# A change to a kernel

A Trainium2 kernel in raw Bass. Each change is traced through the code before it is run; then its result is given, and at the end why.

## The inputs

From the reference program:

~~~python
kernel_name = 'mk_decoder_postln_d1_seqx_r4_8f1ff5'
~~~

The reference program's inputs, by name, type and shape:

~~~text
x: float32 [32, 256, 256]
ctx_1024: float32 [32, 256, 256]
mask_BxS2_bk1: bool [32, 256]
L0_attn_ln1_w: float32 [4, 256]
L0_attn_conv_w: float32 [4, 256, 4]
L0_attn_conv_b: float32 [4, 256]
L0_attn_wi: float32 [4, 4, 64, 64]
L0_attn_wf: float32 [4, 4, 64, 64]
L0_attn_wz: float32 [4, 4, 64, 64]
L0_attn_wo: float32 [4, 4, 64, 64]
L0_attn_rker: float32 [4, 4, 64, 4, 64]
L0_attn_cell_b: float32 [4, 4, 4, 64]
L0_attn_gn_w: float32 [4, 256]
L0_attn_ln2_w: float32 [4, 256]
L0_attn_ff_up: float32 [4, 256, 672]
L0_attn_ff_down: float32 [4, 336, 256]
L0_attn_post_w: float32 [256]
L0_xattn_Wq: float32 [256, 1024]
L0_xattn_Wkv: float32 [256, 2048]
L0_xattn_Wo: float32 [1024, 256]
L0_xattn_bo: float32 [256]
L0_ffn_w_gate: float32 [1024, 256]
L0_ffn_w_up: float32 [1024, 256]
L0_ffn_w_down: float32 [256, 1024]
~~~

## The kernel

This version passes the check below. Parts that the changes do not touch are left out, as marked.

~~~python
from contextlib import ExitStack
import concourse.bass as bass
from concourse import mybir
F32 = mybir.dt.float32
F16 = mybir.dt.float16
BF16 = mybir.dt.bfloat16
U8 = mybir.dt.uint8
U32 = mybir.dt.uint32
ACT = mybir.ActivationFunctionType
ALU = mybir.AluOpType
AX_X = mybir.AxisListType.X
P = 128
B, S, D = 32, 256, 256
LAYERS, DH, TAPS, UP = 4, 64, 4, 336
HEADS = D // DH
HALF = D // P
GATES = 4
# ... lines 18 to 26 left out
XRING, NRING, MRING, ORING = 6, 4, 4, 4
# ... lines 28 to 41 left out
SLOTS = 2
QT = S // P
SHARED = 8
def carried(nc, ctx, a):
    def sb(name, shape, dt=F32):
        return ctx.enter_context(nc.sbuf_tensor(name, shape, dt))
    k = {"gate": sb("gate", [P, QT, FF]), "hidden": sb("hidden_f32", [P, QT, FF]), "scores": sb("scores", [P, SHARED, 2 * S]),
         "sums": sb("exps_of_both_halves", [P, SHARED, S]), "x": sb("x_tokens", [P, SLOTS, QT, D]),
         "context": sb("context_features", [P, SLOTS, HALF, S]), "ff": sb("ff_raw", [P, 3, HALF * FF]),
         "post": sb("post_scale", [P, D]), "bo": sb("bo", [P, D]), "mask": sb("mask_words", [P, KT * B // 4], U32),
         "loaded": ctx.enter_context(nc.semaphore("weights2_loaded")),
         "batch_loaded": [ctx.enter_context(nc.semaphore(f"batch_loaded{i}")) for i in range(SLOTS)]}
    def flat(t):
        return t.rearrange("p a n -> p (a n)")
    pieces = [(k["mask"][:], a["mask"]), (k["post"][:], a["post"].broadcast_to([P, D])), (k["bo"][:], a["bo"].broadcast_to([P, D]))]
    for n in range(HALF):
        for c in range(0, INNER, 512):
            at = n * INNER + c
            pieces.append((flat(k["gate"][:])[:, at:at + 512], a["wq"][:, n, c:c + 512]))
# ... lines 61 to 68 left out
    for i in range(SLOTS):
# ... lines 70 to 80 left out
def slstm(nc, ctx, a, x4, pieces):
# ... lines 82 to 85 left out
    bank = ctx.enter_context(nc.psum_tensor("banks", [P, 8, 512], F32))
    UPG, UPV, FD, CV = 4, 5, 6, 7
    wg = sb("gate_weights", [P, LAYERS, HALF, GATES, DH])
    rk = sb("recurrent_weights", [P, LAYERS, HALF, GATES, DH])
# ... lines 90 to 98 left out
    BIAS = 2 * 512
# ... lines 100 to 104 left out
    bias = sb("bias_parts", [P, BIAS], F16)
# ... lines 106 to 124 left out
    sf = sb("softplus_of_minus_f", [P, D])
    dl = sb("minus_decay_logit", [P, D])
    spb = sb("growth_logs", [P, D])
    sp = sb("growth", [P, D])
    td = sb("tanh_half_d", [P, D])
    stat2, stat1 = sb("bn_stats_ln2", [P, 6]), sb("bn_stats_ln1", [P, 6])
    moments = sb("moments", [P, 18])
    head_stat, mv2, mv1 = moments[:, 0:12].rearrange("p (n k) -> p n k", k=6), moments[:, 13:15], moments[:, 16:18]
# ... lines 133 to 137 left out
    xm = sb("after_cell", [P, MRING, D])
# ... lines 139 to 142 left out
    xnt = sb("normed_features", [P, NRING, HALF, P])
# ... lines 144 to 150 left out
    xnt_ready, xmt_ready, ht_ready, hidt_ready = (sem("normed_transposed"), sem("after_cell_transposed"), sem("h_transposed"),
# ... lines 152 to 154 left out
    xnt_copied, xmt_copied, ht_copied, hidt_copied = (sem("normed_copied"), sem("after_cell_copied"), sem("h_copied"),
                                                      sem("hidden_copied"))
    growth_exp, growth_log, f_exp, f_log = sem("growth_exp"), sem("growth_log"), sem("f_exp"), sem("f_log")
    log_rstd_done, rstd_done = sem("log_rstd_done"), sem("rstd_done")
    z_done, td_done, o_done, gelu_done, ct_done = (sem("tanh_z_done"), sem("tanh_d_done"), sem("tanh_o_done"),
                                                  sem("gelu_done"), sem("tanh_conv_done"))
    hid_done, grown, ls_done, v_done, sf_done, d_ready = (sem("hid_done"), sem("growth_done"), sem("normaliser_done"),
                                                         sem("minus_i_done"), sem("softplus_done"), sem("decay_ready"))
    gn_stat, ln2_stat, ln2_mv, ln1_stat, ln1_mv = [sem(n) for n in (
        "gn_stat", "ln2_stat", "ln2_mean_var", "ln1_stat", "ln1_mean_var")]
    yn_done, xm_done, xn_done, cell_added, cell_scaled, ratio_done, h_done, xs_done, xo_done = [sem(n) for n in (
# ... lines 166 to 170 left out
    def gates_of(j):
        q = 2 * (j % 2)
        return bank[:, q:q + 2, :].rearrange("p r (n g d) -> p r n g d", n=HALF, g=GATES)
    def gate(j, g):
        return gates_of(j).rearrange("p r n g d -> p (r n) g d")[:, :, g, :]
# ... lines 176 to 178 left out
    def reach(engine, semaphore, count):
        if count > 0:
            engine.wait_ge(semaphore, count)
# ... lines 182 to 185 left out
    def heads(ap):
        return ap.rearrange("p (h d) -> p h d", h=HEADS)
# ... lines 188 to 191 left out
    with nc.Block() as block:
        @block.sync
        def _(sy):
            for dst, src in ((wg, a["gate_w"]), (rk, a["rker"]), (up, a["ff_up"]), (down, a["ff_down"]), (conv_w, a["conv_w"]), (conv_b, a["conv_b"]),
                             (ln1, a["ln1"]), (ln2, a["ln2"]), (gnc, a["gn_w"]), (rows, a["bias"])):
# ... lines 197 to 200 left out
            sy.dma_start(bias[64:64 + 3 * LAYERS, 512:BIAS], bias[0:3 * LAYERS, 512:BIAS]).then_inc(bias_moved, DMA)
# ... lines 202 to 205 left out
            for j in range(STEPS):
                reach(sy, xm_done, j - 1)
                reach(sy, x_loaded, DMA * j)
                sy.dma_start(xr[group(0), (j + 1) % XRING, :], row(a["x"], j + 1)).then_inc(x_loaded, DMA)
                sy.wait_ge(xo_done, j + 1)
                reach(sy, x_moved, DMA * j)
                reach(sy, x_stored, DMA * j)
# ... lines 213 to 221 left out
        def _(pe):
            def transposes(b, at, src, done):
                for n in range(HALF):
                    mm = nc.tensor.transpose(bank[:, b, at + n * P:at + (n + 1) * P], src[:, n * P:(n + 1) * P], ident[:])
                mm.then_inc(done, 1)
            def by_head(j, w, src, g0, g1):
                for n in range(HALF):
                    for l in range(LAYERS):
                        for odd in range(2):
                            r = slice(DH * odd, DH * odd + DH)
                            at = n * GATES * DH
                            mm = nc.tensor.matmul(bank[group(l), 2 * (j % 2) + odd, at + g0 * DH:at + g1 * DH], src[r, n, group(l)],
                                                  w[r, l, n, g0:g1, :].rearrange("p g d -> p (g d)"), start=False, stop=True,
                                                  skip_group_check=True)
                return mm
            def add_bias(j):
                for l in range(LAYERS):
                    for odd in range(2):
                        r = slice(DH * odd, DH * odd + DH)
                        mm = nc.tensor.matmul(bank[group(l), 2 * (j % 2) + odd, :], pick16[r, group(l)], bias[r, 512 * odd:512 * odd + 512],
                                              start=True, stop=False, skip_group_check=True)
                return mm
# ... lines 244 to 255 left out
                        mm = nc.tensor.matmul(bank[group(l), b, 0:UP], xmt[:, n, group(l)], up[:, l, n, at:at + UP], start=n == 0,
                                              stop=n == HALF - 1, skip_group_check=True)
                return mm
            def feed_down():
                for i in range(UTILES):
                    for l in range(LAYERS):
                        mm = nc.tensor.matmul(bank[group(l), FD, 0:D], hidt[:, i, group(l)], down[:, l, i, :],
                                              start=i == 0, stop=i == UTILES - 1, skip_group_check=True)
                return mm
            def hidden_features(j):
                for i in range(UTILES):
                    mm = nc.tensor.transpose(hidden_of(j)[:, i, :], hid[:, i * UT:(i + 1) * UT], ident[:])
                return mm
            pe.wait_ge(w_step, UP_SCALED)
            for l in range(LAYERS):
                for m in range(2):
                    for n in range(HALF):
                        mm = nc.tensor.matmul(bank[:, 2 * l + m, 0:UP], mean_w[:], up[:, l, n, m * UP:(m + 1) * UP], start=n == 0,
                                              stop=n == HALF - 1)
            mm.then_inc(up_means, 1)
            pe.wait_ge(w_ready, 1)
            pe.wait_ge(const_made, 4)
            pe.wait_ge(bias_moved, 2 * DMA)
# ... lines 279 to 288 stand in the diff
                by_head(j, wg, xst, 0, 2)
# ... lines 290 to 304 stand in the diff
            def copy(dst, src, scale=1.0):
                return nc.scalar.activation(dst, src, ACT.Copy, scale=scale)
            def both(ap):
                return ap.rearrange("p n t -> p (n t)")
            nc.scalar.preload_act_table(ACT.Gelu)
# ... lines 310 to 317 stand in the diff
                nc.scalar.activation(ct[:], part[:, j % 2, 0], ACT.Tanh).then_inc(ct_done, 1)
                reach(act, g_done, j)
                reach(act, rstd_done, j)
                nc.scalar.activation(gl[:], bank[:, UPG, 0:UP], ACT.Gelu, scale=rs2).then_inc(gelu_done, 1)
                nc.scalar.preload_act_table_set(LOG_EXP)
# ... lines 323 to 333 stand in the diff
                nc.scalar.activation(rstd[:], lrs[:], ACT.Exp, scale=-0.5).then_inc(rstd_done, 1)
                act.wait_ge(rec_done, j + 1)
                nc.scalar.activation(heads(fb[:]), gate(j, 1), ACT.Exp).then_inc(f_exp, 1)
                copy(both(xmt[:]), bank[:, CV, D:]).then_inc(xmt_copied, 1)
                act.wait_ge(f_exp, j + 1)
                nc.scalar.activation(fb[:], fb[:], ACT.Ln, bias=1.0).then_inc(f_log, 1)
                nc.scalar.preload_act_table(ACT.Gelu)
            act.wait_ge(f_log, STEPS)
        @block.vector
        def _(dve):
            n = 0
            for buf, val in ((xr, 0.0), (h, 0.0), (half_r, 0.0), (ls, NEVER), (dl, 0.0), (xm, 0.0), (xst, 0.0), (prod, 0.0), (hid, 0.0),
                             (hidt, 0.0), (xnt, 0.0), (xmt, 0.0), (gl, 0.0), (xn, 0.0), (stat2, 0.0), (rstd, 0.0), (eps, EPS), (bias, 0.0), (pick16, 0.0),
                             (mean_w, 1.0 / D), (begun, 0.25 * H_SCALE), (never, 0.0)):
                nc.vector.memset(buf[:], val).then_inc(w_step, 1)
                n += 1
            dve.wait_ge(w_step, n)
            for l in range(LAYERS):
                nc.vector.memset(begun[group(l), 0:LAG * l + LEAD + 1], 0.0).then_inc(w_step, 1)
                nc.vector.memset(never[group(l), 0:LAG * l + LEAD + 1], NEVER).then_inc(w_step, 1)
                n += 2
            nc.vector.bn_stats(stat2[:], xm[:, 0]).then_inc(w_step, 1)
            n += 1
# ... lines 357 to 365 left out
            for l in range(LAYERS):
                for m in range(HALF):
                    w_ = wg[:, l, m, 2:4, :].rearrange("p g d -> p (g d)")
# ... lines 369 to 371 left out
            for w_ in (wg, rk):
# ... lines 373 to 390 left out
            f_ = rows[:, 0:1024].rearrange("p (h g d) -> p h g d", h=HEADS, g=GATES)[:, :, 1, :]
# ... lines 392 to 396 left out
            nc.vector.scalar_tensor_tensor(out=rows_rest[:], in0=rows[:], scalar=ROW_SCALE, in1=rows_hi[:], op0=ALU.mult,
                                           op1=ALU.subtract).then_inc(bias_made, 1)
# ... lines 399 to 401 left out
            nc.vector.tensor_tensor(rows_lo[:], rows_rest[:], rows_mid[:], ALU.subtract).then_inc(bias_made, 1)
            nc.vector.tensor_scalar(bias[0:3 * LAYERS], rows_hi[:], part_of[:, 0:1], None, ALU.mult).then_inc(bias_made, 1)
            dve.wait_ge(bias_made, 7)
            nc.vector.scalar_tensor_tensor(out=bias[0:3 * LAYERS], in0=rows_mid[:], scalar=part_of[:, 1:2], in1=bias[0:3 * LAYERS], op0=ALU.mult,
                                           op1=ALU.add).then_inc(bias_made, 1)
            dve.wait_ge(bias_made, 8)
            nc.vector.scalar_tensor_tensor(out=bias[0:3 * LAYERS], in0=rows_lo[:], scalar=part_of[:, 2:3], in1=bias[0:3 * LAYERS], op0=ALU.mult,
                                           op1=ALU.add).then_inc(bias_made, 1)
            nc.vector.tensor_scalar(pick16[0:3 * LAYERS], pick[:], 1.0 / ROW_SCALE, None, ALU.mult).then_inc(bias_made, 1)
            dve.wait_ge(up_means, 1)
            for l in range(LAYERS):
                for m in range(HALF):
                    w_ = up[:, l, m, :].rearrange("p (k n) -> p k n", k=2)
                    nc.vector.tensor_tensor(w_, w_, bank[:, 2 * l:2 * l + 2, 0:UP], ALU.subtract).then_inc(w_step, 1)
                    n += 1
            dve.wait_ge(w_step, n)
            for b in (UPG, UPV):
                nc.vector.memset(bank[:, b, :], 0.0).then_inc(w_step, 1)
                n += 1
            dve.wait_ge(w_step, n)
            dve.wait_ge(bias_made, 10)
            dve.sem_inc(w_ready, 1)
            dve.wait_ge(first_gates, 1)
# ... lines 425 to 443 stand in the diff
                                                   in0=gates_of(j - 1)[:, :, n, 3, :], scalar=1.0, in1=heads_of(half_r[:], n),
                                                   op0=ALU.add, op1=ALU.mult).then_inc(h_done, 1)
                reach(dve, up_done, j)
                dve.wait_ge(gelu_done, j + 1)
                nc.vector.scalar_tensor_tensor(out=hid[:], in0=bank[:, UPV, 0:UP], scalar=rs2, in1=gl[:], op0=ALU.mult,
                                               op1=ALU.mult).then_inc(hid_done, 1)
# ... lines 450 to 467 stand in the diff
                else:
                    nc.vector.tensor_tensor(heads(ls[:]), heads(sp[:]), gate(j - 1, 0), ALU.add).then_inc(ls_done, 1)
                dve.wait_ge(rstd_done, j + 1)
                nc.vector.tensor_scalar(by_half(xn[:], "r n d"), by_half(xr[:, j % XRING, :], "r n d", False), mv1[:, 0:1], rs1,
                                        ALU.subtract, ALU.mult).then_inc(xn_done, 1)
                dve.wait_ge(cen_ready, j + 1)
                for r in range(2):
                    for n in range(HALF):
                        at = slice(r * P + n * DH, r * P + n * DH + DH)
                        add = nc.vector.scalar_tensor_tensor(out=xm[:, j % MRING, at], in0=bank[:, UPG + r, UP + n * DH:UP + n * DH + DH],
                                                             scalar=rs[:, 2 * n + r:2 * n + r + 1], in1=xr[:, (j - 3) % XRING, at],
                                                             op0=ALU.mult, op1=ALU.add)
                add.then_inc(xm_done, 1)
                dve.wait_ge(f_log, j + 1)
                nc.vector.scalar_tensor_tensor(out=heads(sf[:]), in0=heads(fb[:]), scalar=40.0, in1=gate(j, 1), op0=ALU.min,
# ... lines 483 to 497 stand in the diff
            nc.gpsimd.memset(ones[:], 1.0).then_inc(made, 1)
            nc.gpsimd.memset(onesr[:], 1.0).then_inc(made, 1)
            pool.wait_ge(made, 2)
            nc.gpsimd.affine_select(out=ident[:], in_=ones[:], compare_op=ALU.is_equal, fill=0.0, base=0,
                                    pattern=[[1, P]], channel_multiplier=-1).then_inc(const_made, 1)
            nc.gpsimd.affine_select(out=which[:], in_=onesr[:, 0:3 * LAYERS].rearrange("p (g k) -> p g k", k=3), compare_op=ALU.is_equal, fill=0.0,
                                    base=0, pattern=[[3, LAYERS], [1, 3]], channel_multiplier=-1).then_inc(const_made, 1)
            nc.gpsimd.affine_select(out=pick[:].rearrange("p (g b) -> p g b", b=B), in_=onesr[:].rearrange("p (g b) -> p g b", b=B),
                                    compare_op=ALU.is_ge, fill=0.0, base=0, pattern=[[-3, LAYERS], [0, B]],
                                    channel_multiplier=1).then_inc(const_made, 1)
            pool.wait_ge(const_made, 3)
            nc.gpsimd.affine_select(out=pick[:].rearrange("p (g b) -> p g b", b=B), in_=pick[:].rearrange("p (g b) -> p g b", b=B),
                                    compare_op=ALU.is_ge, fill=0.0, base=2, pattern=[[3, LAYERS], [0, B]],
                                    channel_multiplier=-1).then_inc(const_made, 1)
            pool.wait_ge(w_ready, 1)
            def products(i, n, j):
                return nc.gpsimd.tensor_tensor(prod[:, i:i + n], xnt[:, j % NRING].rearrange("p n t -> p (n t)")[:, None, :].broadcast_to(
                    [P, n, HALF * P]), taps[:, i:i + n].rearrange("p k n l b -> p k (n l b)"), ALU.mult)
            for j in range(STEPS):
                new, old = part[:, j % 2], part[:, (j + 1) % 2]
                reach(pool, xnt_copied, j)
                reach(pool, conv_done, j)
                products(0, 1, j - 1).then_inc(taps_first, 1)
                products(1, 1, j - 1).then_inc(taps_second, 1)
                reach(pool, sum2_done, j)
# ... lines 523 to 530 left out
def attend_and_feed(nc, ctx, a, x4, out, kept):
# ... lines 532 to 535 left out
    SLOTS = 2
    QT = S // P
# ... lines 538 to 544 left out
    bank = ctx.enter_context(nc.psum_tensor("banks2", [P, 8, 512], F32))
# ... lines 546 to 548 left out
    gate, hf, pr, psum, xt, cb, ff_raw, post, bo, mask_words = [kept[n] for n in (
        "gate", "hidden", "scores", "sums", "x", "context", "ff", "post", "bo", "mask")]
# ... lines 551 to 561 left out
    x4t = sb("layers_out", [P, SLOTS, QT, D])
    x1 = sb("x1_tokens", [P, QT, D])
    x1b = sb("x1_plus_bo", [P, SLOTS, QT, D])
    pstat, pmv, plr, prs = (sb("x1_bn_stats", [P, QT, 6]), sb("x1_mean_var", [P, QT, 2]), sb("x1_log_rstd", [P, QT]),
                            sb("x1_rstd", [P, QT]))
    xc_hi = sb("batch_inputs_hi", [P, SLOTS, 2, HALF, S], F16)
    xc_lo = sb("batch_inputs_lo", [P, SLOTS, 2, HALF, S], F16)
# ... lines 569 to 577 left out
    stat = sb("bn_stats", [P, QT, 6])
# ... lines 579 to 592 left out
    res = sb("result", [P, SLOTS, QT, D])
# ... lines 594 to 600 left out
    x1_mom, x1_rst, x1_step, x1_bo_done, x1_turned, x1_hi_done, x1_split = [sem(n) for n in (
        "x1_moments", "x1_rstd_step", "x1_step", "x1_bo_done", "x1_transposed", "x1_hi_done", "x1_split")]
    in_split = sem("inputs_split")
    unit_ready, hi_done, lo_done, v_done = sem("unit_ready"), sem("unit_hi_done"), sem("unit_lo_done"), sem("v_done")
# ... lines 605 to 610 left out
    gu_ready, gate_done, h_done, hquant_step = sem("gu_ready"), sem("gate_done"), sem("h_done"), sem("hquant_step")
    hqt_ready, hqt_done = sem("hqt_ready"), sem("hqt_done")
    down_ready, z_done, zmv_done, zrstd_step, res_done = (sem("down_ready"), sem("z_done"), sem("zmv_done"),
                                                          sem("zrstd_step"), sem("res_done"))
    w_raw = [gate[:].rearrange("p a n -> p (a n)"), hf[:].rearrange("p a n -> p (a n)"),
# ... lines 616 to 630 left out
    QUANT, QUANT_H, X1_OPS, MOMENTS = 9, 12, 6, 8
# ... lines 632 to 635 left out
    with nc.Block() as block:
        @block.sync
        def _(sp):
            def load(n):
                i = n % SLOTS
                if n >= SLOTS:
                    sp.wait_ge(x1_step, X1_OPS * (n - 1))
                    sp.wait_ge(in_split, 2 * (n - 1))
                sp.dma_start(x4t[:, i], token_rows(x4, FIRST, n)).then_inc(in_loaded[i], DMA)
                if n >= SLOTS:
                    sp.dma_start(xt[:, i], token_rows(a["x"], 0, n)).then_inc(in_loaded[i], DMA)
                    sp.dma_start(cb[:, i], a["ctx"][:, :, n]).then_inc(in_loaded[i], DMA)
            def store(f):
                if f > 0:
                    sp.wait_ge(out_stored, f * STORE)
                sp.sem_inc(result_free, 1)
                for tt in range(QT):
                    sp.wait_ge(res_done, f * QT + tt + 1)
                    sp.dma_start(out[f:f + 1, tt * P:(tt + 1) * P, :].rearrange("o t d -> t (o d)"),
                                 res[:, f % SLOTS, tt]).then_inc(out_stored, DMA)
# ... lines 656 to 663 left out
            sp.wait_ge(out_stored, B * STORE)
        @block.gpsimd
        def _(pool):
            def context_split(n):
                i = n % SLOTS
                pool.wait_ge(in_loaded[i], LOADS2 * DMA * (n // SLOTS + 1))
# ... lines 670 to 673 left out
                nc.gpsimd.tensor_tensor(xc_lo[:, i, 1], cb[:, i], xc_hi[:, i, 1], ALU.subtract).then_inc(in_split, 1)
            def residual(n):
                pool.wait_ge(x1_step, X1_OPS * (n + 1))
                if n > 1:
                    pool.wait_ge(xa_done, QT * (n - 1))
                nc.gpsimd.tensor_tensor(x1b[:, n % SLOTS], x1[:], bo[:, None, :].broadcast_to([P, QT, D]), ALU.add).then_inc(x1_bo_done, 1)
# ... lines 680 to 684 left out
            def attended_lo(j, q):
                pool.wait_ge(ot_hi_done, QUADS * j + q + 1)
                nc.gpsimd.tensor_tensor(ot_lo[:, 2 * q:2 * q + 2, :], ot[:, q % 2], ot_hi[:, 2 * q:2 * q + 2, :],
                                        ALU.subtract).then_inc(ot_split, 1)
# ... lines 689 to 715 left out
        def _(pe):
            def unit(j, u):
# ... lines 718 to 724 left out
                if u >= SPLIT + 2:
                    pe.wait_ge(v_done, QUARTERS * j + u - SPLIT - 1)
                elif u >= UBANKS and (j > 0 or u != SPLIT + 1):
                    pe.wait_ge(lo_done, SPLIT * j + u - UBANKS + 1)
                elif j == 0 and u == UBANKS - 1:
                    pe.wait_ge(v_done, QUARTERS)
# ... lines 731 to 737 left out
                if m < 2:
                    for i in range(2):
                        for part, (w_, x_) in enumerate(parts):
                            for h in range(HALF):
                                mm = nc.tensor.matmul(bank[:, b, i * S:(i + 1) * S],
                                                      w_[:, m, h, (2 * n + i) * P:(2 * n + i + 1) * P], x_[:, j % SLOTS, src, h, :],
                                                      start=part == 0 and h == 0, stop=part == 2 and h == HALF - 1)
                else:
                    kt, c = n // 2, n % 2
                    for part, (w_, x_) in enumerate(parts):
                        for h in range(HALF):
                            mm = nc.tensor.matmul(bank[:, b, :], x_[:, j % SLOTS, src, h, kt * P:(kt + 1) * P],
# ... lines 750 to 783 left out
            def attend(j, q, half):
                n = QUADS * j + q
                if half == 0:
                    pe.wait_ge(exp_done, 4 * (n + 1))
                    if q == 0:
                        pe.wait_ge(v_done, QUARTERS * (j + 1))
# ... lines 790 to 794 left out
            def x1_features(n):
                pe.wait_ge(x1_step, X1_OPS * (n + 1))
                if n > 1:
                    pe.wait_ge(h_done, ROUNDS * (n - 1))
# ... lines 799 to 819 left out
            def feed_in(j, r):
# ... lines 821 to 825 left out
                if r == 0 and j > 0:
                    pe.wait_ge(z_done, QT * j)
                for m, read in enumerate((gate_done, h_done)):
# ... lines 829 to 913 left out
        def _(act):
            def exps(j, i):
                act.wait_ge(clip_done, AHEADS * j + i + 1)
                nc.scalar.activation(pr[:, i % RING, :], pr[:, i % RING, :], ACT.Exp, scale=S_SCALE).then_inc(exp_done, 1)
            def rstds(j, var_done, step, src, log, dst):
                act.wait_ge(var_done, 2 * QT * (j + 1))
                nc.scalar.activation(log[:], src[:, :, 1], ACT.Ln, bias=eps[:]).then_inc(step, 1)
                act.wait_ge(step, 2 * j + 1)
                nc.scalar.activation(dst[:], log[:], ACT.Exp, scale=-0.5).then_inc(step, 1)
# ... lines 923 to 927 left out
            def silu(j, r):
                tt, c = r // 2, r % 2
                act.wait_ge(gu_ready, ROUNDS * j + r + 1)
                nc.scalar.activation(gate[:, tt, c * 512:(c + 1) * 512], bank[:, FFB, :], ACT.Silu,
                                     scale=deq[:, tt, 0:1]).then_inc(gate_done, 1)
# ... lines 933 to 937 left out
            def unit_hi(j, u):
# ... lines 939 to 943 left out
                else:
                    kt, c = divmod(u - SPLIT, 2)
                    nc.scalar.activation(v[:, kt, 8 * c:8 * c + 8, :].rearrange("p i d -> p (i d)"), bank[:, unit_bank(u), :],
                                         ACT.Copy).then_inc(v_done, 1)
            def denominators(j, q):
# ... lines 949 to 952 left out
                nc.scalar.activation(den[:, q % 2, :], bank[:, DEN, 0:S], ACT.Ln, scale=W_SCALE).then_inc(den_step, 1)
                act.wait_ge(den_step, 2 * n + 1)
                nc.scalar.activation(den[:, q % 2, :], den[:, q % 2, :], ACT.Exp, scale=-1.0).then_inc(den_step, 1)
# ... lines 956 to 961 left out
            def x1_rstd(n, second):
                act.wait_ge(x1_mom, MOMENTS * n + 2 * QT * (second + 1))
                nc.scalar.activation(plr[:], pmv[:, :, 1], ACT.Ln, bias=eps[:]).then_inc(x1_rst, 1)
                act.wait_ge(x1_rst, 4 * n + 2 * second + 1)
                nc.scalar.activation(prs[:], plr[:], ACT.Exp, scale=-0.5).then_inc(x1_rst, 1)
            def x1_hi(n):
                act.wait_ge(x1_turned, n + 1)
                nc.scalar.activation(xc_hi[:, n % SLOTS, 0].rearrange("p h s -> p (h s)"), bank[:, FFB, :],
# ... lines 970 to 973 left out
            for m in (2, 0):
                nc.scalar.activation(w_hi[:, m].rearrange("p h n -> p (h n)"), w_raw[m], ACT.Copy, scale=W_SCALE).then_inc(w_hi_done, 1)
            def first_copies():
# ... lines 977 to 985 left out
                nc.scalar.activation(wo_hi[:].rearrange("p t n -> p (t n)"), wo_raw, ACT.Copy, scale=W_SCALE).then_inc(wo_split, 1)
# ... lines 987 to 990 left out
            for j in range(B):
                f, later = j - 1, j + 2 if j + 2 < B else None
# ... lines 993 to 1016 left out
                for q in range(QUADS):
                    for i in range(4 * q + 4, 4 * q + 8):
                        if i == 4 * q + 6:
                            if q > 1 and later:
                                x1_rstd(later, q - 2)
# ... lines 1022 to 1043 left out
        def _(dve):
# ... lines 1045 to 1052 left out
            def mean_var(j, src, src_done, done, stat_, mv_):
                for tt in range(QT):
                    dve.wait_ge(src_done, QT * j + tt + 1)
                    nc.vector.bn_stats(stat_[:, tt, :], src[:, tt, :]).then_inc(done, 1)
                for tt in range(QT):
                    dve.wait_ge(done, 2 * QT * j + tt + 1)
                    nc.vector.bn_aggr(mv_[:, tt, :], stat_[:, tt, :]).then_inc(done, 1)
            def normalise(j, dst, src, step, done, mv_, rstd_):
                dve.wait_ge(step, 2 * j + 2)
                for tt in range(QT):
                    nc.vector.tensor_scalar(dst[:, tt, :], src[:, tt, :], mv_[:, tt, 0:1], rstd_[:, tt:tt + 1], ALU.subtract,
# ... lines 1064 to 1077 left out
            def h_max(j, r):
                tt, c = r // 2, r % 2
                dve.wait_ge(h_done, ROUNDS * j + r + 1)
# ... lines 1081 to 1100 left out
            def h_round_up(j, tt):
                round_up(tt, hf, gate, hquant_step, QUANT_H * j + ROUNDS + 3)
            def h_round_down(j, tt):
                round_down(tt, gate, hq, hquant_step, h_quantised(j, tt))
            def unit_lo(j, u):
                hi, lo = unit_parts(u)
                dve.wait_ge(hi_done, SPLIT * j + u + 1)
                nc.vector.tensor_tensor(lo, bank[:, unit_bank(u), :], hi, ALU.subtract).then_inc(lo_done, 1)
            def gated(j, r):
                tt, c = r // 2, r % 2
                dve.wait_ge(gate_done, ROUNDS * j + r + 1)
                nc.vector.scalar_tensor_tensor(out=hf[:, tt, c * 512:(c + 1) * 512], in0=bank[:, FFB + 1, :], scalar=deq[:, tt, 1:2],
                                               in1=gate[:, tt, c * 512:(c + 1) * 512], op0=ALU.mult, op1=ALU.mult).then_inc(h_done, 1)
# ... lines 1114 to 1119 left out
                nc.vector.tensor_tensor(ot[:, q % 2], bank[:, AV, :].rearrange("p (i s) -> p i s", i=2),
                                        den[:, q % 2, None, :].broadcast_to([P, 2, S]), ALU.mult).then_inc(ot_done, 1)
            def last_attended_lo(j):
                q = QUADS - 1
                dve.wait_ge(ot_hi_done, QUADS * j + q + 1)
                dve.wait_ge(ot_split, QUADS * j + q)
                nc.vector.tensor_tensor(ot_lo[:, 2 * q:2 * q + 2, :], ot[:, q % 2], ot_hi[:, 2 * q:2 * q + 2, :],
                                        ALU.subtract).then_inc(ot_split, 1)
            def fed(j):
                for tt in range(QT):
                    dve.wait_ge(down_ready, QT * j + tt + 1)
                    nc.vector.scalar_tensor_tensor(out=z[:, tt, :], in0=bank[:, FFB + tt, 0:D], scalar=deq[:, tt, 2:3],
                                                   in1=x2[:, tt, :], op0=ALU.mult, op1=ALU.add).then_inc(z_done, 1)
                mean_var(j, z, z_done, zmv_done, zstat, zmv)
            def x1_moments(n, second):
                src = (xt if second else x4t)[:, n % SLOTS]
                base = X1_OPS * n + QT
                if not second:
                    dve.wait_ge(in_loaded[n % SLOTS], LOADS2 * DMA * (n // SLOTS + 1))
                for tt in range(QT):
                    if second:
                        dve.wait_ge(x1_step, base + tt + 1)
                    nc.vector.bn_stats(pstat[:, tt, :], src[:, tt, :]).then_inc(x1_mom, 1)
# ... lines 1143 to 1154 stand in the diff
                    nc.vector.scalar_tensor_tensor(out=xt[:, i, tt, :], in0=x4t[:, i, tt, :], scalar=prs[:, tt:tt + 1], in1=xt[:, i, tt, :],
                                                   op0=ALU.mult, op1=ALU.add).then_inc(x1_step, 1)
            def x1_second_norm(n):
                dve.wait_ge(x1_rst, 4 * n + 4)
                if n > 0:
                    dve.wait_ge(x1_bo_done, n)
                    dve.wait_ge(x1_turned, n)
                for tt in range(QT):
                    nc.vector.tensor_scalar(x1[:, tt, :], xt[:, n % SLOTS, tt, :], pmv[:, tt, 0:1], prs[:, tt:tt + 1], ALU.subtract,
                                            ALU.mult).then_inc(x1_step, 1)
            def x1_lo(n):
                i = n % SLOTS
                dve.wait_ge(x1_hi_done, n + 1)
                nc.vector.tensor_tensor(xc_lo[:, i, 0].rearrange("p h s -> p (h s)"), bank[:, FFB, :],
                                        xc_hi[:, i, 0].rearrange("p h s -> p (h s)"), ALU.subtract).then_inc(x1_split, 1)
            nc.vector.memset(ones32[:], 1.0).then_inc(const_step, 1)
            nc.vector.memset(eps[:], EPS).then_inc(const_step, 1)
            dve.wait_ge(const_step, 2)
            dve.sem_inc(consts, 2)
            dve.wait_ge(w_loaded, DMA * kept["loads"])
            def weight_hi(m):
                nc.vector.tensor_scalar(w_hi[:, m].rearrange("p h n -> p (h n)"), w_raw[m], W_SCALE, None, ALU.mult).then_inc(w_split, 1)
            def weight_lo(m):
                nc.vector.scalar_tensor_tensor(out=w_lo[:, m].rearrange("p h n -> p (h n)"), in0=w_raw[m], scalar=W_SCALE,
                                               in1=w_hi[:, m].rearrange("p h n -> p (h n)"), op0=ALU.mult, op1=ALU.subtract).then_inc(w_split, 1)
            def first_lows():
                weight_hi(1)
                dve.wait_ge(w_split, 1)
                weight_lo(1)
                dve.wait_ge(w_hi_done, 1)
                weight_lo(2)
                unit_lo(0, 0)
# ... lines 1187 to 1193 stand in the diff
                weight_lo(0)
                x1_second_norm(0)
                x1_lo(0)
                nc.vector.tensor_scalar(top[:], mask_u8, 2 * CLIP / S_SCALE, -CLIP / S_SCALE, ALU.mult, ALU.add).then_inc(const_step, 1)
                for m in range(3):
                    unit_lo(0, QUARTERS + m)
                    nc.vector.tensor_reduce(ff_part[:, m:m + 1], ff_raw[:, m, :], AX_X, ALU.add, apply_absolute_value=True).then_inc(ff_parts, 1)
                unit_lo(0, SPLIT - 1)
                dve.wait_ge(wo_split, 1)
                nc.vector.scalar_tensor_tensor(out=wo_lo[:].rearrange("p t n -> p (t n)"), in0=wo_raw, scalar=W_SCALE,
                                               in1=wo_hi[:].rearrange("p t n -> p (t n)"), op0=ALU.mult, op1=ALU.subtract).then_inc(wo_split, 1)
                dve.wait_ge(const_step, 3)
# ... lines 1206 to 1212 stand in the diff
                clip(0, 3)
                dve.wait_ge(ff_sums, 1)
                nc.vector.tensor_scalar(ff_mean[:], bank[:, FFB + 1, 0:3], 1.0 / (D * FF), 1e-5, ALU.mult, ALU.max).then_inc(ff_op, 1)
                dve.wait_ge(ff_op, 1)
                nc.vector.tensor_scalar(ff_half[:], ff_mean[:], 0.5, None, ALU.mult).then_inc(ff_op, 1)
                nc.vector.tensor_scalar(ff_minus_half[:], ff_mean[:], -0.5, None, ALU.mult).then_inc(ff_op, 1)
                dve.wait_ge(ff_op, 3)
            def ternary(m):
                dve.wait_ge(ff_below, m + 1)
                nc.vector.scalar_tensor_tensor(out=ff_t[:, m, :], in0=ff_raw[:, m, :], scalar=ff_half[:, m:m + 1], in1=ff_t[:, m, :],
                                               op0=ALU.is_gt, op1=ALU.subtract).then_inc(ff_op, 1)
                if m == 2:
                    dve.wait_ge(ff_op, 6)
                    dve.sem_inc(ff_ready, 1)
            def x_norm(f):
                mean_var(f, xa, xa_done, mv_done, stat, mv)
            def result(f):
                if f > 1:
                    dve.wait_ge(result_free, f)
                normalise(f, res[:, f % SLOTS], z, zrstd_step, res_done, zmv, zrstd)
            for j in range(B):
                f, later = j - 1, j + 2 if j + 2 < B else None
                if j == 0:
# ... lines 1236 to 1257 left out
                        clip(j, i)
                if j > 0:
                    h_max(f, ROUNDS - 1)
                    h_steps(f)
                    h_round_up(f, 0)
                for s_ in range(2 * QUADS):
                    q = s_ // 2
                    if q + 1 < QUADS:
                        clip(j, 2 * s_ + 4)
                        clip(j, 2 * s_ + 5)
                    if s_ % 2 and q + 1 < QUADS:
                        attended(j, q)
                    if s_ == 2 and j + 1 < B:
                        x1_lo(j + 1)
                    if j > 0:
                        if s_ == 0:
                            h_round_down(f, 0)
                        if s_ == 1:
                            h_round_up(f, 1)
                        if s_ == 2:
                            h_round_down(f, 1)
                    if later:
# ... lines 1280 to 1289 stand in the diff
                attended(j, QUADS - 1)
                last_attended_lo(j)
                if j > 0:
                    fed(f)
                dve.wait_ge(att_ready, j + 1)
                dve.wait_ge(x1_bo_done, j + 1)
                for tt in range(QT):
                    nc.vector.scalar_tensor_tensor(out=xa[:, tt, :], in0=bank[:, OUTB, tt * D:(tt + 1) * D], scalar=1.0 / W_SCALE,
                                                   in1=x1b[:, j % SLOTS, tt, :], op0=ALU.mult, op1=ALU.add).then_inc(xa_done, 1)
            f = B - 1
            x_norm(f)
            result(f - 1)
            normalise(f, x2, xa, rstd_step, x2_done, mv, rstd)
            x_scales(f)
            x_steps(f)
            for tt in range(QT):
                x_quantise(f, tt)
            for r in range(ROUNDS):
                gated(f, r)
            for r in range(ROUNDS):
                h_max(f, r)
            h_steps(f)
            h_round_up(f, 0)
# ... lines 1313 to 1317 left out
def kernel(**inputs):
# ... lines 1319 to 1333 left out
    gates = gates.reshape(LAYERS, GATES, 2, HALF, DH, DH).transpose(2, 5, 0, 3, 1, 4).reshape(P, LAYERS, HALF, GATES, DH)
    rker = g["L0_attn_rker"].reshape(LAYERS, 2, HALF, DH, GATES, DH).transpose(1, 3, 0, 2, 4, 5).reshape(P, LAYERS, HALF, GATES, DH)
    cell_b = g["L0_attn_cell_b"]
    arrays = {
# ... lines 1338 to 1341 left out
        "gn_w": np.repeat(g["L0_attn_gn_w"].reshape(LAYERS, 2, HALF, DH).transpose(1, 0, 2, 3), DH, axis=0), "post": np.ascontiguousarray(g["L0_attn_post_w"][None]),
        "conv_w": by_heads(g["L0_attn_conv_w"], TAPS), "conv_b": by_heads(g["L0_attn_conv_b"]), "bias": np.repeat(cell_b.reshape(LAYERS, -1), 3, axis=0),
# ... lines 1344 to 1357 left out
~~~

## The check

Each version is built for the chip and then run in the instruction-level simulator with its race detector on. The run must end, and the outputs must be finite and agree with the reference within bounds. A version can fail by a data race, a semaphore race, a deadlock, NaN or inf, wrong values, a read of memory that it has not written, or a refusal by the build. The simulator fills memory that was never written with NaN and refuses most reads of bytes that still belong to an earlier tile.

## Change 1, to the kernel above

~~~diff
--- before.py
+++ after.py
@@ -279,10 +279,10 @@
             add_bias(0)
             add_bias(1).then_inc(first_gates, 1)
             for j in range(STEPS):
-                transposes(CV, D, xm[:, (j - 1) % MRING], xmt_ready)
                 transposes(CV, 0, xn, xnt_ready)
                 pe.wait_ge(h_done, HALF * (j + 1))
                 transposes(FD, D, h, ht_ready)
+                transposes(CV, D, xm[:, (j - 1) % MRING], xmt_ready)
                 pe.wait_ge(hid_done, j + 1)
                 hidden_features(j - 1).then_inc(hidt_ready, 1)
                 pe.wait_ge(xs_done, j + 1)
@@ -290,15 +290,17 @@
                 pe.wait_ge(ht_copied, j + 1)
                 by_head(j, rk, ht, 0, GATES).then_inc(rec_done, 1)
                 centred().then_inc(cen_ready, 1)
-                pe.wait_ge(ls_done, j + 1)
-                add_bias(j + 1)
-                pe.wait_ge(xnt_copied, j + 1)
-                by_head(j + 1, wg, xnt[:, j % NRING], 2, GATES)
+                pe.wait_ge(hidt_copied, j + 1)
+                pe.wait_ge(grown, j + 1)
                 feed_down().then_inc(down_done, 1)
                 pe.wait_ge(xmt_copied, j + 1)
                 pe.wait_ge(xm_done, j + 1)
                 feed_up(UPG, 0).then_inc(g_done, 1)
                 feed_up(UPV, UP).then_inc(up_done, 1)
+                pe.wait_ge(ls_done, j + 1)
+                add_bias(j + 1)
+                pe.wait_ge(xnt_copied, j + 1)
+                by_head(j + 1, wg, xnt[:, j % NRING], 2, GATES)
             pe.wait_ge(up_done, STEPS)
         @block.scalar
         def _(act):
@@ -310,8 +312,8 @@
             act.wait_ge(first_gates, 1)
             for j in range(STEPS):
                 reach(act, v_done, j)
+                nc.scalar.activation(gate(j - 1, 3), gate(j - 1, 3), ACT.Tanh, scale=0.5).then_inc(o_done, 1)
                 nc.scalar.activation(gate(j - 1, 2), gate(j - 1, 2), ACT.Tanh).then_inc(z_done, 1)
-                nc.scalar.activation(gate(j - 1, 3), gate(j - 1, 3), ACT.Tanh, scale=0.5).then_inc(o_done, 1)
                 reach(act, d_ready, j)
                 nc.scalar.activation(td[:], dl[:], ACT.Tanh, scale=-0.5).then_inc(td_done, 1)
                 act.wait_ge(conv_done, j + 1)
@@ -323,11 +325,14 @@
                 nc.scalar.activation(spb[:], dl[:], ACT.Exp).then_inc(growth_exp, 1)
                 act.wait_ge(ht_ready, j + 1)
                 copy(both(ht[:]), bank[:, FD, D:], 1.0 / H_SCALE).then_inc(ht_copied, 1)
+                act.wait_ge(xmt_ready, j + 1)
+                copy(both(xnt[:, j % NRING]), bank[:, CV, 0:D]).then_inc(xnt_copied, 1)
+                act.wait_ge(growth_exp, j + 1)
+                act.wait_ge(ht_copied, j + 1)
+                nc.scalar.activation(bank[:, FD, D:], spb[:], ACT.Ln, bias=1.0).then_inc(growth_log, 1)
                 act.wait_ge(hidt_ready, j + 1)
                 copy(hidt[:], hidden_of(j - 1)).then_inc(hidt_copied, 1)
-                act.wait_ge(growth_exp, j + 1)
-                nc.scalar.activation(gate(j - 1, 1), heads(spb[:]), ACT.Ln, bias=1.0).then_inc(growth_log, 1)
-                copy(both(xnt[:, j % NRING]), bank[:, CV, 0:D]).then_inc(xnt_copied, 1)
+                act.wait_ge(gn_stat, HALF * (j + 1))
                 act.wait_ge(ln1_mv, j + 1)
                 nc.scalar.activation(lrs[:], variances, ACT.Ln, bias=eps[:]).then_inc(log_rstd_done, 1)
                 act.wait_ge(log_rstd_done, j + 1)
@@ -425,19 +430,19 @@
             dve.wait_ge(first_x, DMA)
             for j in range(STEPS):
                 cell = gate(j - 1, 2)
-                dve.wait_ge(o_done, j + 1)
+                dve.wait_ge(z_done, j + 1)
                 nc.vector.scalar_tensor_tensor(out=cell, in0=heads(half_r[:]), scalar=-2.0 / H_SCALE, in1=cell, op0=ALU.mult,
                                                op1=ALU.add).then_inc(cell_added, 1)
                 dve.wait_ge(cell_added, j + 1)
                 dve.wait_ge(td_done, j + 1)
                 nc.vector.scalar_tensor_tensor(out=cell, in0=heads(td[:]), scalar=1.0, in1=cell, op0=ALU.add,
                                                op1=ALU.mult).then_inc(cell_scaled, 1)
+                reach(dve, ln2_stat, j)
+                nc.vector.bn_aggr(mv2, stat2[:]).then_inc(ln2_mv, 1)
                 dve.wait_ge(cell_scaled, j + 1)
                 nc.vector.scalar_tensor_tensor(out=heads(half_r[:]), in0=cell,
                                                scalar=0.25 * H_SCALE if j >= STARTED else begun[:, j:j + 1],
                                                in1=heads(half_r[:]), op0=ALU.mult, op1=ALU.add).then_inc(ratio_done, 1)
-                reach(dve, ln2_stat, j)
-                nc.vector.bn_aggr(mv2, stat2[:]).then_inc(ln2_mv, 1)
                 dve.wait_ge(ratio_done, j + 1)
                 for n in range(HALF):
                     nc.vector.scalar_tensor_tensor(out=h[:, n * P:(n + 1) * P].rearrange("p (r d) -> p r d", r=2),
@@ -450,18 +455,19 @@
                 dve.wait_ge(ct_done, j + 1)
                 nc.vector.scalar_tensor_tensor(out=xst[:].rearrange("p n t -> p (n t)"), in0=ct[:], scalar=1.0, in1=part[:, j % 2, 0],
                                                op0=ALU.add, op1=ALU.mult).then_inc(xs_done, 1)
-                for n in range(HALF):
-                    dve.wait_ge(h_done, HALF * j + n + 1)
-                    nc.vector.bn_stats(head_stat[:, n, :], h[:, n * P:(n + 1) * P].rearrange("p (r d) -> p d r", r=2)).then_inc(gn_stat, 1)
                 reach(dve, x_moved, DMA * j)
                 reach(dve, x_loaded, DMA * j)
                 nc.vector.bn_stats(stat1[:], xr[:, j % XRING, :]).then_inc(ln1_stat, 1)
                 dve.wait_ge(ln1_stat, j + 1)
                 nc.vector.bn_aggr(mv1, stat1[:]).then_inc(ln1_mv, 1)
+                for n in range(HALF):
+                    dve.wait_ge(h_done, HALF * j + n + 1)
+                    nc.vector.bn_stats(head_stat[:, n, :], h[:, n * P:(n + 1) * P].rearrange("p (r d) -> p d r", r=2)).then_inc(gn_stat, 1)
                 dve.wait_ge(growth_log, j + 1)
-                nc.vector.scalar_tensor_tensor(out=heads(sp[:]), in0=gate(j - 1, 1), scalar=40.0, in1=heads(dl[:]), op0=ALU.min,
+                nc.vector.scalar_tensor_tensor(out=sp[:], in0=bank[:, FD, D:], scalar=40.0, in1=dl[:], op0=ALU.min,
                                                op1=ALU.max).then_inc(grown, 1)
                 dve.wait_ge(grown, j + 1)
+                dve.wait_ge(hidt_copied, j + 1)
                 if j < STARTED:
                     nc.vector.scalar_tensor_tensor(out=heads(ls[:]), in0=heads(sp[:]), scalar=never[:, j:j + 1], in1=gate(j - 1, 0),
                                                    op0=ALU.add, op1=ALU.add).then_inc(ls_done, 1)
@@ -483,15 +489,15 @@
                                                op1=ALU.max).then_inc(sf_done, 1)
                 dve.wait_ge(ls_done, j + 1)
                 nc.vector.tensor_tensor(heads(v[:]), heads(ls[:]), gate(j, 0), ALU.subtract).then_inc(v_done, 1)
-                dve.wait_ge(xm_done, j + 1)
-                nc.vector.bn_stats(stat2[:], xm[:, j % MRING]).then_inc(ln2_stat, 1)
-                dve.wait_ge(v_done, j + 1)
-                nc.vector.scalar_tensor_tensor(out=dl[:], in0=v[:], scalar=-60.0, in1=sf[:], op0=ALU.max,
-                                               op1=ALU.subtract).then_inc(d_ready, 1)
                 dve.wait_ge(down_done, j + 1)
                 reach(dve, x_moved, DMA * (j - ORING + 1))
                 reach(dve, x_stored, DMA * (j - ORING + 1))
                 nc.vector.tensor_tensor(xo[:, j % ORING], bank[:, FD, 0:D], xm[:, (j - 2) % MRING], ALU.add).then_inc(xo_done, 1)
+                dve.wait_ge(v_done, j + 1)
+                nc.vector.scalar_tensor_tensor(out=dl[:], in0=v[:], scalar=-60.0, in1=sf[:], op0=ALU.max,
+                                               op1=ALU.subtract).then_inc(d_ready, 1)
+                dve.wait_ge(xm_done, j + 1)
+                nc.vector.bn_stats(stat2[:], xm[:, j % MRING]).then_inc(ln2_stat, 1)
             dve.wait_ge(xo_done, STEPS)
         @block.gpsimd
         def _(pool):
@@ -1143,12 +1149,13 @@
                 for tt in range(QT):
                     dve.wait_ge(x1_mom, MOMENTS * n + 2 * QT * second + tt + 1)
                     nc.vector.bn_aggr(pmv[:, tt, :], pstat[:, tt, :]).then_inc(x1_mom, 1)
-            def x1_first_norm(n):
+            def x1_centre(n):
+                for tt in range(QT):
+                    dve.wait_ge(x1_mom, MOMENTS * n + QT + tt + 1)
+                    nc.vector.scalar_tensor_tensor(out=x4t[:, n % SLOTS, tt, :], in0=x4t[:, n % SLOTS, tt, :], scalar=pmv[:, tt, 0:1],
+                                                   in1=post[:], op0=ALU.subtract, op1=ALU.mult).then_inc(x1_step, 1)
+            def x1_residual(n):
                 i, base = n % SLOTS, X1_OPS * n
-                for tt in range(QT):
-                    dve.wait_ge(x1_mom, MOMENTS * n + QT + tt + 1)
-                    nc.vector.scalar_tensor_tensor(out=x4t[:, i, tt, :], in0=x4t[:, i, tt, :], scalar=pmv[:, tt, 0:1], in1=post[:],
-                                                   op0=ALU.subtract, op1=ALU.mult).then_inc(x1_step, 1)
                 dve.wait_ge(x1_rst, 4 * n + 2)
                 for tt in range(QT):
                     dve.wait_ge(x1_step, base + tt + 1)
@@ -1187,7 +1194,8 @@
                 unit_lo(0, 1)
                 x1_moments(0, 0)
                 unit_lo(0, 2)
-                x1_first_norm(0)
+                x1_centre(0)
+                x1_residual(0)
                 unit_lo(0, 3)
                 x1_moments(0, 1)
                 dve.wait_ge(w_hi_done, 2)
@@ -1206,7 +1214,8 @@
                 clip(0, 0)
                 clip(0, 1)
                 x1_moments(1, 0)
-                x1_first_norm(1)
+                x1_centre(1)
+                x1_residual(1)
                 x1_moments(1, 1)
                 x1_second_norm(1)
                 clip(0, 2)
@@ -1280,10 +1289,12 @@
                         if s_ == 3:
                             x1_moments(later, 0)
                         if s_ == 4:
-                            x1_first_norm(later)
+                            x1_centre(later)
                         if s_ == 5:
+                            x1_residual(later)
+                        if s_ == 6:
                             x1_moments(later, 1)
-                        if s_ == 6:
+                        if s_ == 7:
                             x1_second_norm(later)
                     if j == 0 and s_ in (3, 5, 7):
                         ternary(s_ // 2 - 1)
~~~

### Trace

**1. The diff, in order.**
- PE head: `transposes(CV, D, xm…)` moves behind the xn and h transposes.
- PE tail: `feed_down` and both `feed_up` calls move ahead of `add_bias(j + 1)` and `by_head(j + 1, …)`; waits on `hidt_copied` and `grown` are added.
- ACT: the o tanh goes before the z tanh. The xnt copy moves up behind a new `xmt_ready` wait. The growth Ln writes `bank[:, FD, D:]` instead of `gate(j - 1, 1)` and precedes the hidt copy. A `gn_stat` wait is added.
- DVE: the first wait becomes `z_done`; the mv2 aggregation moves earlier; `gn_stat` follows ln1; `sp` reads FD; `hidt_copied` is waited before ls; xo moves ahead of dl and the stat2 statistics.
- Second phase: `x1_first_norm` splits into `x1_centre` and `x1_residual`. Slots become 4, 5, 6, 7.

**2. Bank CV (7).** The PE writes CV[0:256] from xn, then, after h, CV[256:512] from xm. Could ACT read the low half while the PE writes the high half, a bank conflict? The xnt copy now follows `act.wait_ge(xmt_ready, j + 1)`, the later of the two writes. The next trip's write into CV is after `pe.wait_ge(xmt_copied, j + 1)` and `pe.wait_ge(xnt_copied, j + 1)`; both ACT reads are over.

The xn transpose is now first in a trip with no wait beside it. The PE passed `xm_done, j + 1` in the previous trip, and xm follows xn on the in-order DVE. At j=0 the PE waited for `w_ready`, after the memsets. DVE rewrites xn only after `growth_log`, which follows `ht_ready`, hence the PE's read of xn.

**3. Bank FD (6), the new home of growth.** The accesses in trip j run as follows: PE writes h features into [256:512]; ACT copies them; ACT writes Ln there after `ht_ready` and `ht_copied, j + 1`; DVE reads for `sp`; PE writes [0:256] in `feed_down`; DVE reads for xo.

Can `feed_down` meet the Ln write or the sp read? It follows `pe.wait_ge(grown, j + 1)`, and `grown` follows `growth_log`. Can the next h transpose meet the xo read? It needs `h_done` 2(j+2), which DVE raises after xo in its own queue. The Trainium skill's PSUM page has collisions per bank and quadrant, so all these halves count as one; every pair is ordered.

Operands: `bank[:, FD, D:]`, `sp` and `dl` are all [128,256]; only one is in PSUM, and the Ln output is fp32. Flat order replaces `heads` on both sides, so elements agree. `feed_down` starts its own group at i=0 in each quadrant and does not rely on growth's columns.

**4. Gate banks.** `hidden_of` is in left-out lines; its argument and the new waits suggest the gate banks of j-1. Under that reading, hidden features need `hid_done`, after the h step has read gate 3 and the ratio step gate 2. The remaining reader is ls on gate 0, now behind `dve.wait_ge(hidt_copied, j + 1)`. Growth no longer lives in gate 1, so writing it before the hidden copy cannot spoil the hidden values.

`add_bias(j + 1)` clears the same pair, for j=0 banks 2 and 3. It follows both `hidt_copied, j + 1` and `ls_done, j + 1`. `by_head(j + 1, wg, …)` still follows its bias, and the next trip adds xst and rk terms into it. Accumulation order is kept.

**5. Tanh order.** Is gate 3 finished when h reads it, with only `z_done` waited? The o tanh is issued before z, and ScalarE is strict FIFO by the Trainium skill's PSUM page. `z_done` j+1 therefore covers both, and DVE does not share the bank with the o tanh.

**6. Statistics.** `variances` needs the head statistics and mv1; mv1 is now first. The added `gn_stat, HALF * (j + 1)` wait makes ACT hold for 2, 4, … and `ln1_mv` follows. mv2 is aggregated earlier still, after `ln2_stat, j`; the preceding trip's `rstd_done` means ACT has finished reading the old one. stat2 is written last in trip j and aggregated in j+1, as required. The rstd overwrite at j follows hid through `ln1_mv`.

**7. Cycle test.** At j=0: gelu needs no prior counts; DVE makes h, then hid; PE passes h, xm, hidden; ACT passes ht, xnt, Ln, hidt; DVE passes growth and ls. ACT's rstd needs DVE statistics issued before the growth wait. PE passes rec and centred, so xm and f_log complete. `feed_down` needs only hidt and growth, so DVE's earlier `down_done` wait is met without dl. xo's store waits look back ORING trips. A middle trip adds only `up_done, j` and `g_done, j`, raised before the PE's trailing gate work. No cycle.

**8. Buffers.** hidt is overwritten only after `hidt_ready`, behind the previous `feed_down` in PE order. xmt is overwritten after `rec_done`, behind the previous `feed_up`. xnt has four slots. dl is rewritten after td, exp and sp have read it: `growth_log` and `grown` lie between.

**9. Last trip.** `pe.wait_ge(up_done, STEPS)` no longer covers the final `by_head`, nor `dve.wait_ge(xo_done, STEPS)` the final dl and stat2 writes. Could the second phase overwrite xnt or wg under that matmul? Only the Block's exit separates them, and what it emits is not printed. The results are unused; this remains a residual race risk.

**10. Second phase.** Centre raises x1_step base+1, +2; residual waits those and `x1_rst` 4n+2, raising +3, +4; the second moments wait +3, +4. The totals remain 6 and 8. ACT's `x1_rstd(later, 0)` sits before exps(14) and needs slot 3; the second, at q=3, needs slot 6, reached after clip 15. `x1_second_norm` at slot 7 needs that rstd and the features of j+1. For j=0, ternary(2) still follows it. pmv is overwritten only after centre, and prs only after residual. `first_lows` calls the halves back to back, as before.

**11. Weighing.** The riskiest new access is growth in FD beside `feed_down`; `pe.wait_ge(grown, j + 1)` closes it. No printed line gives a failure. The uncovered tail of step 9 is the main doubt, a possible data race. A pass is forecast.

Verdict before the run: it passes the check (chance of passing: 75 in 100).

### Result

The version passed the check. It also gave the right result on a Trainium2 chip.

## Why change 1 passed

A near version failed with a data race:

~~~text
PsumBankConflict: PSUM bank conflict (core 0): DVE READ(banks) and the earlier PE WRITE(banks) both use PSUM bank 2, partitions 0-31, and nothing orders them: the earlier instruction is PE instruction #40 and engine DVE is only synchronized with PE instructions through #38.
Prior Instruction I-2380 :  PE Matmult out=[dt.float32@banks_set+1408:[[4096, 112], [1, 128]]] in=[dt.float32@identity_set:[[128, 128], [1, 128]], dt.float32@hidden_set+112:[[336, 128], [1, 112]]] start_tensor_calc=True stop_tensor_calc=True is_transpose=True tile_size=(128, 128) tile_position=(0, 0) 
[cut]
~~~

From that version to this one:

~~~diff
--- before.py
+++ after.py
@@ -468,4 +468,5 @@
                                                op1=ALU.max).then_inc(grown, 1)
                 dve.wait_ge(grown, j + 1)
+                dve.wait_ge(hidt_copied, j + 1)
                 if j < STARTED:
                     nc.vector.scalar_tensor_tensor(out=heads(ls[:]), in0=heads(sp[:]), scalar=never[:, j:j + 1], in1=gate(j - 1, 0),
~~~

The weakest place is the gate pair of trip j-1. `hidden_features(j - 1)` transposes into it on the PE while DVE still has to read `gate(j - 1, 0)` for `ls`. In the kernel before the change, ACT waited for `hidt_ready` and copied `hidt` before the growth Ln, so DVE's `growth_log` wait also covered the hidden transposes. The change puts that Ln, now into `bank[:, FD, D:]`, ahead of the `hidt_ready` wait, and the cover is lost. The added `dve.wait_ge(hidt_copied, j + 1)` before `ls` restores it.

The near version lacks only that line. Its message names a PE transpose of `hidden_set+112` writing `banks_set+1408`, which is 1408 - 1024 = 384 into bank 2, against a DVE read of bank 2, with DVE synchronized only through PE #38 while the write is #40. The printed part of the message does not name the reader. In the code it is the `ls` instruction: earlier DVE reads of that pair precede `hid_done`, and later DVE reads follow `rstd_done`, which ACT raises after the hidden copy. The columns differ, but the message's rule is per bank and partitions, as is the Trainium skill's PSUM page, which has any two engines collide on one bank and quadrant. The near version on a chip: not run.

The trace in hindsight. The forecast was right. Step 4 decided it: the remaining reader is `ls`, "now behind `dve.wait_ge(hidt_copied, j + 1)`". It rested on a guess about the left-out `hidden_of`; the message's write into bank 2 supports the guess.

Step 5 is false in "DVE does not share the bank with the o tanh": gates 2 and 3 lie in the same two banks, and `z_done` behind the earlier o tanh on ACT is what orders them. Step 7 is false in "adds only `up_done, j` and `g_done, j`": `v_done`, `d_ready`, `rstd_done` and `ln2_stat` are reached at j too; all are raised in the previous trip, so no cycle follows.

Step 10's "before exps(14)" rests on left-out lines. The pass settles step 9's doubt about the Block's exit for the simulator only.

To carry over. When a producer's instruction is moved ahead of another wait on its engine, list what its semaphore used to imply for other engines, and check that each later access by another engine to the same PSUM bank and quadrant is still ordered behind what is lost.
